# A change to a kernel

A Trainium2 kernel in raw Bass. Each change is traced through the code before it is run; then its result is given, and at the end why.

## The inputs

From the reference program:

~~~python
kernel_name = 'mk_prb_d2_jaxref_r8_c8ced8'
~~~

The reference program's inputs, by name, type and shape:

~~~text
L0_attn_x: float32 [2, 512, 256]
L0_attn_Wq: float32 [256, 128]
L0_attn_Wk: float32 [256, 128]
L0_attn_Wkg1: float32 [256, 16]
L0_attn_Wkg2: float32 [16, 128]
L0_attn_bkg2: float32 [128]
L0_attn_Wv: float32 [256, 256]
L0_attn_Wg: float32 [256, 256]
L0_attn_bg: float32 [256]
L0_attn_Wo: float32 [256, 256]
L0_attn_ln1_w: float32 [256]
L0_attn_ln2_w: float32 [256]
L0_attn_W1: float32 [256, 704]
L0_attn_W3: float32 [256, 704]
L0_attn_W2: float32 [704, 256]
L0_ffn_w_gate_up: float32 [2048, 256]
L0_ffn_w_proj: float32 [256, 1024]
L1_attn_w_qkv: float32 [256, 768]
L1_attn_b_qkv: float32 [768]
L1_attn_w_out: float32 [256, 256]
L1_attn_b_out: float32 [256]
L1_ffn_Wq: float32 [256, 256]
L1_ffn_Wk: float32 [256, 256]
L1_ffn_Wv: float32 [256, 256]
L1_ffn_Wo: float32 [256, 256]
L1_ffn_w_ln1: float32 [256]
L1_ffn_w_ln2: float32 [256]
L1_ffn_Wr: float32 [8, 256]
L1_ffn_Wg: float32 [8, 512, 256]
L1_ffn_Wu: float32 [8, 512, 256]
L1_ffn_Wd: float32 [8, 256, 512]
~~~

## The kernel

This version passes the check below. Parts that the changes do not touch are left out, as marked.

~~~python
import math
import numpy as np
import concourse.bass as bass
from concourse import mybir
from concourse.alu_op_type import AluOpType as ALU
F32 = mybir.dt.float32
F32R = mybir.dt.float32r
BF16 = mybir.dt.bfloat16
I32 = mybir.dt.int32
U32 = mybir.dt.uint32
ACT = mybir.ActivationFunctionType
AX = mybir.AxisListType
P = 128
D = 256
KC = D // P
CH = 512
NC = 2
TPC = CH // P
NT = NC * TPC
# ... lines 20 to 24 left out
SWO = [sum(SW[:i]) for i in range(6)]
SWH = sum(SW)
NE = 8
# ... lines 28 to 48 left out
BLOCKS = 2 * NC * CH // P + NE - 1
ROW = D + 2
EW = 3072
NWB = 4
NXG = 4
ROUTE = [("tri", P), ("ones", P), ("carry", NE * NT), ("blocks", BLOCKS), ("ln2", D)]
CONST = [("ident", P), ("sel", 8 * P), ("selt", 15 * H), ("rope", TPC * 8), ("iota", 8), ("one", 2), ("mask", P)]
class Tally:
    def __init__(self, sem, order):
        self.sem, self.order, self.n = sem, order, 0
    def tick(self, key):
        self.n += 1
        known = self.order.setdefault(key, self.n)
        assert known == self.n, (key, known, self.n)
        return self.sem, 1
    def upto(self, key):
        return self.sem, self.order.get(key, 1)
def build(nc, orders, w_pack, t_pack, c_pack, r_pack, e_pack, vec_pack, bias_pack, x_in, out):
    from contextlib import ExitStack
    ctx = ExitStack()
    with ctx:
        tallies = {}
        def tally(name):
            tallies[name] = Tally(ctx.enter_context(nc.semaphore(name)), orders.setdefault(name, {}))
            return tallies[name]
        def sem(name):
            return ctx.enter_context(nc.semaphore(name))
# ... lines 76 to 96 left out
        X = sb("X", [NT, D], F32)
        rows = sb("rows", [NT, ROW], F32)
        XN = rows[:, :, 0:D]
        XA = sb("XA", [NT, D], F32)
        XTh = sb("XTh", [KC, NC * CH], F32R)
        XTl = sb("XTl", [KC, NC * CH], F32R)
        x1_at = cursor[0]
        X1h = sb("X1h", [KC, NC * CH], F32R)
        X1l = sb("X1l", [KC, NC * CH], F32R)
        NSTG = 3
        stg = sb("stg", [NSTG, STG], F32)
        mlp_at = cursor[0]
# ... lines 109 to 116 left out
        i8 = sb("i8", [TPC, 8], U32)
        region = cursor[0]
        def plan(items, start):
            o, made = start, {}
            for name, shape, dt in items:
                made[name] = at(name, shape, dt, o)
                o += size(shape, dt)
                assert o <= limit, (name, o, limit)
            return made, o
        r0, o = plan([("VTh", [2, NC * CH], F32R), ("VTl", [2, NC * CH], F32R), ("U", [3, CH], F32),
                      ("S", [2, CH], F32), ("QS", [2, CH], F32)], region)
        ffw_at = o
        m0, o = plan([("wgu", [KC, 2048], F32R), ("wpr", [8, D], F32R)], o)
        m1, _ = plan([("w1h", [2, SWH], F32R), ("w1l", [2, SWH], F32R), ("w3h", [2, SWH], F32R),
                      ("w3l", [2, SWH], F32R)], ffw_at)
        qka_at = o
        m2, o = plan([("QT", [NC * CH], F32), ("KT", [NC * CH], F32), ("AT", [NC * CH], F32)], o)
        m3, _ = plan([("w2h", [6, D], F32R), ("w2l", [6, D], F32R)], qka_at)
# ... lines 135 to 139 left out
        m4, o = plan(names0 + [("sel", [8, P], F32R), ("selt", [15 * H], F32), ("KGh", [CH], F32R), ("KGl", [CH], F32R),
                      ("sq", [1, CH], F32), ("acc", [2, CH], F32)], o)
        m5, o1 = plan([("OT", [2, CH], F32), ("otok", [TPC, D], F32), ("cen", [TPC, D], F32)], proj_w_at)
        assert o1 <= o_w_at
        m6, o2 = plan([("wf", [2, CH], F32), ("wb", [CH], BF16), ("ab", [2, CH], BF16), ("sgn", [2, CH], BF16),
                       ("ms", [2, CH], BF16), ("wq", [2, CH], BF16)], o)
        L0 = {**r0, **m0, **m1, **m2, **m3, **m4, **m5, **m6}
        slot_at = [region + 32768, region]
        stacks = []
        for s in range(2):
            q, o = plan([(f"Qs{s}", [H, CH], BF16), (f"Ks{s}", [H, CH], BF16)], slot_at[s])
            stacks.append((q[f"Qs{s}"], q[f"Ks{s}"]))
        qkv_w, _ = plan([("qkv0h", [2 * 768], F32R), ("qkv0l", [2 * 768], F32R), ("qkv1h", [2 * 768], F32R),
                         ("qkv1l", [2 * 768], F32R)], slot_at[1])
        l1, o = plan([("Va0", [NT, H, 17], F32), ("Va1", [NT, H, 17], F32)], region + 65536)
        l1b, o1 = plan([("PTb", [4, 1280], F32), ("lgT", [CH], F32), ("lgs", [TPC, 8], F32),
                        ("Osb", [CH], F32), ("mtok", [TPC, 12], BF16), ("mT", [2, CH], BF16),
                        ("route", [sum(n for _, n in ROUTE)], F32), ("blank", [ROW], F32), ("choice", [NT, 2], F32),
                        ("share", [2, NT], F32), ("hot", [2, NE, NT], F32), ("both", [NE * NT], F32),
                        ("upto", [NE * NT], F32), ("before", [NE * NT], F32), ("place", [2, NE, NT], F32),
                        ("counts", [4, NE], F32), ("within", [BLOCKS, NE], F32), ("owner", [BLOCKS], F32),
                        ("owner_i", [BLOCKS], I32), ("slot", [2, NT], F32), ("slot_i", [2, NT], U32)], o)
        l1a, _ = plan([("P3", [2, 3, 4, CH], BF16)], o)
        l1c, o2 = plan([("qkt", [3, CH], F32), ("rr", [2, CH], F32), ("rt", [2, 32, 4], F32)], mlp_at)
# ... lines 164 to 170 stand in the diff
        moe.update(m)
        m, _ = plan([("wb3", [EW], F32)], region + 65536)
# ... lines 173 to 178 stand in the diff
        CONSTS = 16 * (len(CONST) + 2)
        Wh, Wl = {}, {}
        for n in ("kg1", "q", "k", "v", "g", "kg2", "o"):
            Wh[n], Wl[n] = L0[n + "h"], L0[n + "l"]
        for n in ("w1", "w3", "w2"):
            Wh[n], Wl[n] = L0[n + "h"], L0[n + "l"]
# ... lines 185 to 189 left out
            a = t[:]
            return a if len(a.shape) == 2 else a.rearrange("p a b -> p (a b)")
        def wv(t, n):
# ... lines 193 to 198 stand in the diff
        s_stg = [sem(f"stage{i}_loaded") for i in range(NSTG)]
        s_wf = [sem("ternary0_loaded"), sem("ternary1_loaded")]
# ... lines 201 to 213 stand in the diff
        mm = tally("products_done")
        w_split = tally("weights_split")
        xn_ready = tally("normed_ready")
# ... lines 217 to 219 left out
        dproj = tally("projection_taken")
# ... lines 221 to 260 left out
        blank_set = tally("blank_row_set")
        mixed = tally("choices_marked")
        placed = tally("slots_ready")
        share_set = tally("row_shares_set")
        bxh = tally("block_rows_turned")
        bgate = tally("block_gate")
# ... lines 267 to 272 stand in the diff
            first[u] = len(steps)
            n = FF_STEPS if u[0] == "ff" else 6
            steps += [(u, m, n) for m in range(n)]
        def steps_of(u):
            return [s for s in range(len(steps)) if steps[s][0] == u]
        FF = [s for c in range(NC) for s in steps_of(("ff", c))]
        SWS = [s for c in range(NC) for s in steps_of(("sw", c))]
# ... lines 280 to 287 left out
        N_GLA = NC * H
        ff_slot = {4 + int(1.5 * s): s for s in FF}
        later = {11: [("ot", 0, 0)], 19: [("ot", 0, 1)], 35: [("ot", 1, 1)]}
# ... lines 291 to 304 left out
        ORDER = [("norm", 0, 0), ("norm", 0, 1), ("tr", 0), ("norm", 1, 0), ("norm", 1, 1), ("cast",), ("proj", 0), ("tr", 1),
                 ("z", 0)] + early(0) + [("e1", 0), ("proj", 1), ("sp", 0)] + early(1)
# ... lines 307 to 309 left out
        later[0] = [("sp", 1)]
        for c in range(NC):
# ... lines 312 to 314 left out
        for i in range(N_GLA + 4):
# ... lines 316 to 334 left out
            if i - 1 in ff_slot and ff_slot[i - 1] == FF[-1]:
                ORDER += [("out", s) for s in FF[-LAG:]] + [("ss", NC - 1)]
# ... lines 337 to 344 left out
        TAIL = [[("otok", 1, 0)], [("otok", 1, 1)], [("gn", 1, 0)], [("gn", 1, 1)], [("gn", 1, 2)], [("got", 1, 0)], [("got", 1, 1)],
                [("wo", 1, 0)], [("wo", 1, 1)], [("rms", 1, 0)], [("xat", 1, 0)], [("xat", 1, 1)],
                [("ln", 0, 1)], [("l1", 0, "x1", 0), ("l1", 0, "x1", 1)]]
# ... lines 348 to 362 left out
        ORDER += [("hm", SWS[-1])] + [("l1", 0, "xt", 0), ("l1", 0, "xt", 1)] + [("out", s) for s in SWS[-LAG:]]
        NORM_1 = [("ln", 1, 0), ("ln", 1, 1), ("l1", 1, "x1", 0), ("l1", 1, "x1", 1), ("l1", 1, "xt", 0), ("l1", 1, "xt", 1)]
# ... lines 365 to 367 left out
        N_TILES = 2 * NT
# ... lines 369 to 382 left out
        after = {}
        for n in range(4):
            a, c = branch(n)
            at0 = H * n + 21
            chain = [("at", n, 0), ("at", n, 1), ("wout", n, 0), ("wout", n, 1)]
# ... lines 388 to 422 left out
        for i in range(BLOCKS):
            if i + 1 < BLOCKS:
                ORDER.append(("bx", i + 1))
            ORDER.append(("gu", i))
            if i >= 1:
# ... lines 428 to 433 stand in the diff
            return 6 + i if last else 7
        def part3(u, part):
            return L1["P3"][:, u // TPC % 2, part, :, u % TPC * P:(u % TPC + 1) * P]
# ... lines 437 to 442 left out
        tri, ones_m = L1["route"][:, 0:P], L1["route"][:, P:2 * P]
        carry = L1["route"][:, 2 * P:2 * P + NE * NT]
        block_no = L1["route"][:, 2 * P + NE * NT:2 * P + NE * NT + BLOCKS]
        ln2_row = L1["route"][:, 2 * P + NE * NT + BLOCKS:2 * P + NE * NT + BLOCKS + D]
        def raw_half(i, half):
            return wb[i % NWB][:, half * KC * EI:(half + 1) * KC * EI].rearrange("p (k n) -> p k n", k=KC)
# ... lines 449 to 455 left out
        def _(sp):
            sp.dma_start(X[:, 0:TPC, :], x_in[0].rearrange("(t p) d -> p t d", p=P)).then_inc(s_x[0], 16)
# ... lines 458 to 465 left out
            sp.dma_start(X[:, TPC:NT, :], x_in[1].rearrange("(t p) d -> p t d", p=P)).then_inc(s_x[1], 16)
# ... lines 467 to 478 left out
                sp.dma_start(L0["wf"][:, i % 2, :], t_pack[:, p * CH:(p + 1) * CH]).then_inc(s_wf[i % 2], 16)
            for j in range(n0, LAST_JOB["qkv0"] + 1):
                load(j)
            sp.wait_ge(*y.upto(SWS[-1]))
            sp.dma_start(L1["route"][:], r_pack).then_inc(s_route, 16)
            sp.wait_ge(*blank_set.upto("rows"))
            sp.dma_start(sorted_rows.rearrange("(b p) d -> p b d", p=P),
                         L1["blank"][:].unsqueeze(1).broadcast_to([P, BLOCKS, ROW])).then_inc(s_blank, 16)
            def write_pieces(at_):
                sp.wait_ge(*p_l.upto(4 * at_ + 3))
                for pc in range(3):
                    sp.dma_start(pieces[PN[at_], pc].rearrange("(b r) t -> r b t", r=P), L1["P3"][:, at_ % 2, pc])\
                        .then_inc(s_pw[PN[at_]], 16)
            write_pieces(0)
# ... lines 493 to 503 left out
            for it in ORDER:
                if it[0] == "stk":
                    _, n, half, j, g = it
# ... lines 507 to 519 left out
            def block_weights(i):
                if i >= NWB:
                    sp.wait_ge(*by.upto(i - NWB))
                elif i == 0:
                    sp.wait_ge(*placed.upto("owner"))
                    sp.wait_ge(*mm.upto(("st", 3 * H - 1, 2)))
                elif i == 2:
                    sp.wait_ge(*w_split.upto(len(JOBS) - 1))
                elif i == 3:
                    sp.wait_ge(*pv.upto(QUADS - 1))
                e0 = sp.value_load(L1["owner_i"][0:1, i:i + 1], min_val=0, max_val=(NE - 1) * P)
# ... lines 531 to 560 stand in the diff
            def claim(b, who, key):
                if b in held:
                    pe.wait_ge(*held[b][0].upto(held[b][1]))
                held[b] = (who, key)
            def transposes(b, rows, n=TPC):
                for t in range(n):
                    last = nc.tensor.transpose(banks[b][:, t * P:(t + 1) * P], rows(t), ident[:])
# ... lines 568 to 600 left out
            def project(c):
                for k in range(KC):
                    pe.wait_ge(*lo.upto(("x1", 0, c, k)))
                for b, (w, n, col, who, key) in enumerate([
                        ("kg1", P, 0, lo, ("kg", 0, c)), ("q", P, 0, proj, ("q", c)), ("k", P, 0, dproj, ("k", c)),
# ... lines 606 to 610 left out
                for pr in range(2):
                    claim(5 + pr, dproj, ("g", c, pr))
# ... lines 613 to 617 left out
                claim(7, dproj, ("z", c))
# ... lines 619 to 629 left out
            def mlp_in(s, gb, ub):
                (kind, c), m, n = steps[s]
                for b, gate, who in ((gb, True, sgr), (ub, False, hmr)):
# ... lines 633 to 635 left out
                    if kind == "ff":
# ... lines 637 to 643 left out
            def mlp_out(s, yb):
                u, m, n = steps[s]
                kind, c = u
# ... lines 647 to 651 left out
                M = SW[m] if kind == "sw" else P
                if kind == "ff":
# ... lines 654 to 665 left out
            def square_sums(c):
                pe.wait_ge(*accr2.upto(FF_STEPS * (c + 1) - 1))
                claim(4, dproj, ("ss", c))
# ... lines 669 to 672 left out
            def to_tokens(c, pr):
                pe.wait_ge(*ot_copied.upto((c, 1)))
                b = spare(c, pr)
                claim(b, dproj, ("otok", c, pr))
# ... lines 677 to 705 left out
            def qk_project(u):
# ... lines 707 to 712 left out
                claim(u % 2, dproj if a == 0 else qk_act, ("qkt", u))
# ... lines 714 to 791 left out
            def block_transposes(i):
                pe.wait_ge(s_xg[i % NXG], 16 * (i // NXG + 1))
                claim(6, bxh, i)
                for k in range(KC):
                    last = nc.tensor.transpose(banks[6][:, k * P:(k + 1) * P], moe["xg"][:, i % NXG, k * P:(k + 1) * P], ident[:])
                last.then_inc(*mm.tick(("bx", i)))
            def block_in(i):
                xt = moe["xt"][:, i % 2]
                pe.wait_ge(*bxh.upto(i))
                pe.wait_ge(s_wb[i % NWB], 16 * (i // NWB + 1))
# ... lines 802 to 806 left out
            def block_turn(i):
                pe.wait_ge(*bhid.upto(i))
                claim(4, bht, i)
                transposes(4, lambda t: moe["bhm"][:, i % 2, t * P:(t + 1) * P]).then_inc(*mm.tick(("ht", i)))
# ... lines 811 to 817 left out
            for it in ORDER:
# ... lines 819 to 849 left out
                elif op == "wo":
                    _, c, pr = it
# ... lines 852 to 859 left out
                elif op == "l1":
                    _, c, v, k = it
# ... lines 862 to 880 left out
                elif op == "at":
                    _, n, k = it
# ... lines 883 to 885 left out
                elif op == "wout":
                    _, n, pr = it
# ... lines 888 to 895 left out
                    last.then_inc(*mm.tick(("wout", n, pr)))
                elif op == "mt":
                    _, c, k = it
# ... lines 899 to 918 left out
                    nc.tensor.matmul(banks[7][:, 0:NE * NT], ones_m, L1["before"][:], start=False, stop=True,
                                     skip_group_check=True)
# ... lines 921 to 932 left out
        def _(act):
            def link(ins):
                ins.then_inc(*act_chain.tick(act_chain.n))
                act.wait_ge(*act_chain.upto(act_chain.n - 1))
# ... lines 937 to 1021 left out
            for it in ORDER:
# ... lines 1023 to 1032 left out
                elif op == "z":
                    act.wait_ge(*dproj.upto(("z", it[1])))
                    link(nc.scalar.activation(hm[:, 1, :], hm[:, 0, :], ACT.Abs))
                    nc.scalar.activation(hm[:, 1, :], hm[:, 1, :], ACT.Exp, scale=-1.0).then_inc(*decay.tick(("e", it[1])))
                elif op == "e1":
                    act.wait_ge(*dproj.upto(("e1", it[1])))
                    nc.scalar.activation(hm[:, 1, :], hm[:, 1, :], ACT.Ln).then_inc(*decay.tick(("ln", it[1])))
                elif op == "sp":
                    c = it[1]
                    act.wait_ge(*dproj.upto(("sp", c)))
                    nc.scalar.activation(L0["AT"][:, c * CH:(c + 1) * CH], hm[:, 1, :], ACT.Exp, scale=-1.0 / 16)\
                        .then_inc(*decay.tick(("a", c)))
                elif op == "silug":
                    _, c, pr = it
                    act.wait_ge(*dproj.upto(("g", c, pr)))
# ... lines 1048 to 1057 left out
                elif op == "ot":
                    _, c, half = it
# ... lines 1060 to 1066 left out
                elif op in ("got", "xat"):
                    _, c, k = it
                    high(X1h[:, k, c * CH:(c + 1) * CH], spare(c, k), (op, 0, c, k),
                         scale=None if op == "got" else vec[:, 2 + k:3 + k])
                elif op == "l1":
                    _, c, v, k = it
# ... lines 1073 to 1097 left out
                elif op == "at":
                    _, n, k = it
                    c = branch(n)[1]
                    high(XTh[:, k, c * CH:(c + 1) * CH], side(n == 3, k), ("at", n, k))
                elif op == "mt":
                    _, c, k = it
# ... lines 1104 to 1107 left out
                elif op == "rt" and it[2] == 0:
                    act.wait_ge(*dproj.upto(("gap", it[1])))
                    nc.scalar.activation(small[:, 11, 0:TPC], small[:, 10, 0:TPC], ACT.Exp).then_inc(*gate_e.tick(it[1]))
                elif op == "bx":
# ... lines 1112 to 1117 left out
                    nc.scalar.copy(moe["xt"][:, i % 2], banks[6][:, 0:D].rearrange("p (k n) -> p k n", k=KC)).then_inc(*bxh.tick(i))
                elif op == "gu":
# ... lines 1120 to 1123 left out
                    nc.scalar.activation(moe["bsg"][:, i % 2, :], banks[i % 2][:], ACT.Silu).then_inc(*bgate.tick(i))
                elif op == "ht":
# ... lines 1126 to 1129 left out
                    nc.scalar.copy(moe["hT"][:, i % 2, :], banks[4][:]).then_inc(*bht.tick(i))
        @block.vector
        def _(dve):
# ... lines 1133 to 1136 left out
            def link(ins):
                tell(ins)
                told()
# ... lines 1140 to 1165 left out
            def norm_rows(layer, c):
                r1, r2 = small[:, 1, 0:TPC], small[:, 1, TPC:2 * TPC]
                rows = [("xt", XN, r1), ("x1", XA, r2)]
# ... lines 1169 to 1177 left out
            def low(dst, b, hi_t, key, scale=None):
                dve.wait_ge(*hi.upto(key))
                if scale is None:
                    ins = nc.vector.tensor_tensor(dst, banks[b][:], hi_t.bitcast(F32), ALU.subtract)
                else:
                    ins = nc.vector.scalar_tensor_tensor(dst, banks[b][:], scale, hi_t.bitcast(F32), ALU.mult, ALU.subtract)
                ins.then_inc(*lo.tick(key))
            def project(c):
# ... lines 1186 to 1188 left out
                nc.vector.tensor_scalar(L0["KT"][:, cs], banks[2][:], HD ** -0.5, None, ALU.mult).then_inc(*dproj.tick(("k", c)))
                low(L0["VTl"][:, 0, cs], 3, L0["VTh"][:, 0, cs], ("v", 0, c, 0))
                low(L0["VTl"][:, 1, cs], 4, L0["VTh"][:, 1, cs], ("v", 0, c, 1))
            def gate_rows(c, pr):
                dve.wait_ge(*mm.upto(("g", c, pr)))
                t0 = c * TPC + 2 * pr
                nc.vector.tensor_tensor(XA[:, t0:t0 + 2, :], banks[5 + pr][:].rearrange("p (t d) -> p t d", t=2),
                                        bias[:, 0:D].unsqueeze(1).broadcast_to([P, 2, D]), ALU.add)\
                    .then_inc(*dproj.tick(("g", c, pr)))
# ... lines 1198 to 1218 left out
            def mlp(s, ub):
# ... lines 1220 to 1223 left out
                if s == 0:
                    dve.wait_ge(*decay.upto(("a", NC - 1)))
# ... lines 1226 to 1230 left out
            def sum_squares(s):
# ... lines 1232 to 1238 left out
                else:
                    dve.wait_ge(*(accr if pool_sums(s - 1) else accr2).upto(s - 1))
                    ins = nc.vector.tensor_tensor(L0["acc"][:, c, :], L0["acc"][:, c, :], L0["sq"][:, 0, :], ALU.add)
                ins.then_inc(*accr2.tick(s))
            squares_summed = set()
            def ff_out(c):
# ... lines 1245 to 1247 left out
                nc.vector.tensor_scalar(v, banks[4][:, 0:TPC], 1.0 / 1024, EPS_F32, ALU.mult, ALU.add).then_inc(*dproj.tick(("ss", c)))
                dve.wait_ge(*dproj.upto(("ss", c)))
                rsqrt(r, v, TPC, 4)
                for t in range(TPC):
                    g = c * TPC + t
                    nc.vector.scalar_tensor_tensor(X[:, g, :], banks[6 + t // 2][:, t % 2 * D:(t % 2 + 1) * D], r[:, t:t + 1],
                                                   X[:, g, :], ALU.mult, ALU.add).then_inc(*ydone.tick((u, t)))
            def gla_update(i):
                c = i // H
                dve.wait_ge(*mm.upto(("rep", i)))
                if i % H == 0:
                    dve.wait_ge(*decay.upto(("a", c)))
                    dve.wait_ge(*dproj.upto(("k", c)))
# ... lines 1261 to 1269 left out
                nc.vector.tensor_tensor_scan(L0["S"][:, i % 2, :], L0["AT"][:, c * CH:(c + 1) * CH], L0["U"][:, i % 3, :], 0.0,
                                             ALU.mult, ALU.add).then_inc(*sc.tick(i))
            def rows_in(c, pr):
                dve.wait_ge(*mm.upto(("otok", c, pr)))
                nc.vector.tensor_copy(L0["otok"][:, 2 * pr:2 * pr + 2, :].rearrange("p t d -> p (t d)"),
                                      banks[spare(c, pr)][:]).then_inc(*dproj.tick(("otok", c, pr)))
            def group_norm(c, stage):
# ... lines 1277 to 1280 left out
                if stage == 0:
                    for pr in range(2):
                        dve.wait_ge(*dproj.upto(("otok", c, pr)))
# ... lines 1284 to 1318 left out
            def ln2_rows(c):
                r = small[:, 1, 0:TPC]
                dve.wait_ge(s_route, 16)
                for t in range(TPC):
                    g = c * TPC + t
                    ins = nc.vector.scalar_tensor_tensor(XN[:, g, :], XA[:, g, :], r[:, t:t + 1], ln2_row,
# ... lines 1325 to 1333 left out
            def sw_out(c):
                u = ("sw", c)
                for pr in range(2):
                    dve.wait_ge(*y.upto(steps_of(u)[-1]))
                    t0 = c * TPC + 2 * pr
# ... lines 1339 to 1351 left out
            def v_rows(u):
                pr = u // 2
                a, _, t1 = tile(u)
                t0 = t1 - 1
# ... lines 1356 to 1358 left out
                if a == 0:
                    for i in range(2):
                        ins = nc.vector.tensor_tensor(dst[:, i], src[:, i],
# ... lines 1362 to 1367 left out
            def qk_rows(u):
# ... lines 1369 to 1372 left out
                nc.vector.tensor_tensor(q, banks[u % 2][:], bias[:, D:D + 512], ALU.add).then_inc(*dproj.tick(("qkt", u)))
# ... lines 1374 to 1411 left out
            def out_rows(n, pr):
                a, c = branch(n)
                dve.wait_ge(*mm.upto(("wout", n, pr)))
                if a == 0:
                    dve.wait_ge(*x_sum.upto(c))
                t0 = c * TPC + 2 * pr
                src = banks[side(n == 3, pr)][:].rearrange("p (t d) -> p t d", t=2)
                dst, add = ((X, X), (XA, XN))[a]
                nc.vector.tensor_tensor(dst[:, t0:t0 + 2, :], src, add[:, t0:t0 + 2, :], ALU.add)\
                    .then_inc(*dproj.tick(("wout", n, pr)))
            def router_top(c):
                dve.wait_ge(*mm.upto(("lgt", c)))
                nc.vector.tensor_copy(L1["lgs"][:], banks[7][:].rearrange("p (t n) -> p t n", n=P)[:, :, 0:8])\
                    .then_inc(*dproj.tick(("lgt", c)))
                dve.wait_ge(*dproj.upto(("lgt", c)))
# ... lines 1427 to 1429 left out
            def router_index(c):
# ... lines 1431 to 1433 left out
                nc.vector.tensor_tensor(small[:, 10, 0:TPC], m8[:, :, 1], m8[:, :, 0], ALU.subtract).then_inc(*dproj.tick(("gap", c)))
                link(nc.vector.tensor_copy(L1["choice"][:, c * TPC:(c + 1) * TPC, :], i8[:, :, 0:2]))
# ... lines 1436 to 1448 left out
            def count_before():
# ... lines 1450 to 1454 left out
                nc.vector.tensor_tensor(before, upto_, both, ALU.subtract).then_inc(*mixed.tick("before"))
                nc.vector.tensor_copy(rows[:, :, D], L1["share"][:, 0, :]).then_inc(*share_set.tick(0))
            def place_rows():
                dve.wait_ge(*mm.upto("rank"))
                rank, total = banks[7][:, 0:NE * NT], banks[7][:, NE * NT:NE * NT + NE]
                ni, nb, cum, start = (L1["counts"][:, i, :] for i in range(4))
                link(nc.vector.tensor_scalar(ni.bitcast(I32), total, float(P - 1), None, ALU.add))
                link(nc.vector.tensor_single_scalar(ni.bitcast(I32), ni.bitcast(I32), 7, ALU.logical_shift_right))
                link(nc.vector.tensor_copy(nb, ni.bitcast(I32)))
                link(nc.vector.tensor_tensor_scan(cum, ones_m[:, 0:NE], nb, 0.0, ALU.mult, ALU.add))
                tell(nc.vector.tensor_tensor(L1["within"][:], cum.unsqueeze(1).broadcast_to([P, BLOCKS, NE]),
                                             block_no.unsqueeze(2).broadcast_to([P, BLOCKS, NE]), ALU.is_le))
                link(nc.vector.tensor_tensor(start, cum, nb, ALU.subtract))
                pos = L1["place"][:, 1]
                link(nc.vector.scalar_tensor_tensor(pos, start.unsqueeze(2).broadcast_to([P, NE, NT]), float(P),
                                                    rank.rearrange("p (e t) -> p e t", t=NT), ALU.mult, ALU.add))
                tell(nc.vector.tensor_tensor(L1["place"][:, 0], L1["hot"][:, 0], pos, ALU.mult))
                link(nc.vector.tensor_tensor(pos, L1["hot"][:, 1], pos, ALU.mult))
                for j in range(2):
                    tell(nc.vector.tensor_reduce(L1["slot"][:, j, :], L1["place"][:, j].rearrange("p e t -> p t e"), AX.X, ALU.add))
                tell(nc.vector.tensor_reduce(L1["owner"][:], L1["within"][:], AX.X, ALU.add))
# ... lines 1476 to 1479 left out
            for it in ORDER:
                op = it[0]
                if op == "norm":
                    _, c, stage = it
# ... lines 1484 to 1501 left out
                elif op == "z":
# ... lines 1503 to 1506 left out
                    nc.vector.tensor_scalar(hm[:, 0, :], banks[7][:], vec[:, 8:9], None, ALU.add).then_inc(*dproj.tick(("z", c)))
                    dve.wait_ge(*dproj.upto(("z", c)))
                    nc.vector.tensor_scalar(hm[:, 2, :], hm[:, 0, :], -1.0, 0.0, ALU.mult, ALU.max)\
                        .then_inc(*dproj.tick(("neg", c)))
                    gate_rows(c, 0)
                    gate_rows(c, 1)
                elif op == "e1":
                    dve.wait_ge(*decay.upto(("e", it[1])))
                    nc.vector.tensor_scalar(hm[:, 1, :], hm[:, 1, :], 1.0, None, ALU.add).then_inc(*dproj.tick(("e1", it[1])))
                elif op == "sp":
                    dve.wait_ge(*dproj.upto(("neg", it[1])))
                    dve.wait_ge(*decay.upto(("ln", it[1])))
                    nc.vector.tensor_tensor(hm[:, 1, :], hm[:, 1, :], hm[:, 2, :], ALU.add).then_inc(*dproj.tick(("sp", it[1])))
# ... lines 1520 to 1537 left out
                elif op in ("got", "xat"):
                    _, c, k = it
                    cs = slice(c * CH, (c + 1) * CH)
                    low(X1l[:, k, cs], spare(c, k), X1h[:, k, cs], (op, 0, c, k),
                        scale=None if op == "got" else vec[:, 2 + k:3 + k])
                elif op == "wo":
                    _, c, pr = it
                    dve.wait_ge(*mm.upto(("wo", c, pr)))
                    t0 = c * TPC + 2 * pr
                    nc.vector.tensor_tensor(XA[:, t0:t0 + 2, :], banks[spare(c, pr)][:].rearrange("p (t d) -> p t d", t=2),
                                            XN[:, t0:t0 + 2, :], ALU.add).then_inc(*dproj.tick(("wo", c, pr)))
                elif op == "rms":
                    for pr in range(2):
                        dve.wait_ge(*dproj.upto(("wo", it[1], pr)))
# ... lines 1552 to 1556 left out
                elif op == "l1":
                    _, c, v, k = it
# ... lines 1559 to 1576 left out
                elif op == "at":
                    _, n, k = it
# ... lines 1579 to 1581 left out
                elif op == "wout":
                    out_rows(it[1], it[2])
                elif op == "xm":
                    c = it[1]
                    if it[2] == 0:
                        for pr in range(2):
                            dve.wait_ge(*dproj.upto(("wout", c, pr)))
# ... lines 1589 to 1593 left out
                elif op == "mt":
                    _, c, k = it
# ... lines 1596 to 1603 left out
                elif op == "put" and it[1] == 1:
                    dve.wait_ge(s_put[0], 16 * NT)
                    nc.vector.tensor_copy(rows[:, :, D], L1["share"][:, 1, :]).then_inc(*share_set.tick(1))
                elif op == "gu":
# ... lines 1608 to 1610 left out
                    if i >= 2:
                        dve.wait_ge(*mm.upto(("ht", i - 2)))
                    nc.vector.tensor_tensor(moe["bhm"][:, i % 2, :], moe["bsg"][:, i % 2, :], banks[2 + i % 2][:], ALU.mult)\
                        .then_inc(*bhid.tick(i))
# ... lines 1615 to 1624 stand in the diff
                name, c, m, _src = JOBS[j]
                pool.wait_ge(s_stg[j % NSTG], 16 * (j // NSTG + 1))
                h_, l_ = flat(Wh[name])[:, c:c + m], flat(Wl[name])[:, c:c + m]
# ... lines 1628 to 1652 left out
            def mlp(s):
                (kind, c), m, n = steps[s]
                M = SW[m] if kind == "sw" else P
# ... lines 1656 to 1658 left out
                if kind == "ff" and pool_sums(s):
# ... lines 1660 to 1662 left out
                    else:
                        pool.wait_ge(*accr.upto(s - 1))
                        ins = nc.gpsimd.tensor_tensor(L0["acc"][:, c, :], L0["acc"][:, c, :], L0["sq"][:, 0, :], ALU.add)
# ... lines 1666 to 1675 left out
            def rotate(u):
                pool.wait_ge(*dproj.upto(("qkt", u)))
                qv = L1["qkt"][:, u % 3, :].rearrange("p (h d) -> p h d", d=HD)
                wide = lambda lo_, n_: rope[:, u % TPC, lo_:lo_ + n_].unsqueeze(1).broadcast_to([P, 2 * H, n_])
# ... lines 1680 to 1687 left out
            for it in ORDER:
# ... lines 1689 to 1710 left out
                elif op == "xb":
                    c = it[1]
                    pool.wait_ge(*xn_ready.upto((1, c, "xt")))
                    v = X[:, c * TPC:(c + 1) * TPC, :]
                    nc.gpsimd.tensor_tensor(v, v, bias[:, 1024:1280].unsqueeze(1).broadcast_to([P, TPC, D]), ALU.add)\
                        .then_inc(*xbias.tick(c))
                elif op == "ones":
                    if it[1] == 0:
                        pool.wait_ge(*y.upto(SWS[-1]))
                        for a in range(2):
# ... lines 1721 to 1727 stand in the diff
                    else:
                        pool.wait_ge(*mm.upto(("v", N_TILES // 2 - 1)))
                        pool.wait_ge(*xbias.upto(1))
# ... lines 1731 to 1742 left out
                elif op == "xm" and it[2] == 0:
                    c = it[1]
                    for pr in range(2):
                        pool.wait_ge(*dproj.upto(("wout", c, pr)))
                    v = X[:, c * TPC:(c + 1) * TPC, :]
                    nc.gpsimd.tensor_tensor(v, v, XA[:, c * TPC:(c + 1) * TPC, :], ALU.add).then_inc(*x_sum.tick(c))
                elif op == "put":
                    j = it[1]
# ... lines 1751 to 1756 stand in the diff
                            bounds_check=BLOCKS * P - 1, oob_is_err=True).then_inc(s_put[j], 16)
# ... lines 1758 to 1772 stand in the diff
        K, N = w.shape
        kc = (K + P - 1) // P
        o = np.zeros((kc * P, n or N), w.dtype)
        o[:K, :N] = w
        return o.reshape(kc, P, -1).transpose(1, 0, 2).reshape(P, -1)
    by_value = lambda w: w.reshape(w.shape[0], H, HD).transpose(0, 2, 1).reshape(w.shape[0], D)
    seg = {"kg1": rows(f["L0_attn_Wkg1"], P), "q": rows(f["L0_attn_Wq"]), "k": rows(f["L0_attn_Wk"]),
           "v": rows(by_value(f["L0_attn_Wv"])), "g": rows(by_value(f["L0_attn_Wg"])), "kg2": rows(f["L0_attn_Wkg2"]),
           "o": rows(f["L0_attn_Wo"].reshape(H, HD, D).transpose(1, 0, 2).reshape(D, D)),
           "w1": rows(f["L0_attn_W1"]), "w3": rows(f["L0_attn_W3"])}
# ... lines 1783 to 1785 left out
    seg["w2"] = w2.transpose(1, 0, 2).reshape(P, -1)
    qkv = f["L1_attn_w_qkv"].reshape(D, H, 3, HD).transpose(0, 2, 1, 3).reshape(D, 768)
    seg["qkv0"] = rows(qkv)
    seg["qkv1"] = rows(np.concatenate([f["L1_ffn_Wq"].T, f["L1_ffn_Wk"].T, f["L1_ffn_Wv"].T], 1))
    seg["wo0"], seg["wo1"] = rows(f["L1_attn_w_out"]), rows(f["L1_ffn_Wo"].T)
    seg["wr"] = rows(f["L1_ffn_Wr"].T, P)
    for name, n in SEGMENTS:
        assert seg[name].shape == (P, n), (name, seg[name].shape)
    w_pack = np.concatenate([seg[n] for n, _ in SEGMENTS], 1)
    gu = f["L0_ffn_w_gate_up"].reshape(16, P, D).transpose(1, 0, 2).reshape(P, -1)
    pr = f["L0_ffn_w_proj"].reshape(2, P, 1024).transpose(1, 0, 2).reshape(P, -1)
    t_pack = np.concatenate([gu, pr], 1)
    vec = np.zeros((P, 16), np.float32)
    for i, n in enumerate(("L0_attn_ln1_w", "L0_attn_ln2_w", "L1_ffn_w_ln1", "L1_ffn_w_ln2")):
        vec[:, 2 * i:2 * i + 2] = f[n].reshape(2, P).T
    vec[:, 8] = f["L0_attn_bkg2"]
    e_pack = np.concatenate([np.concatenate([rows(f["L1_ffn_Wg"][e].T), rows(f["L1_ffn_Wu"][e].T), rows(f["L1_ffn_Wd"][e].T)], 1)
                             for e in range(NE)], 0)
    b = np.concatenate([f["L0_attn_bg"].reshape(H, HD).T.reshape(-1),
                        f["L1_attn_b_qkv"].reshape(H, 3, HD).transpose(1, 0, 2).reshape(-1), f["L1_attn_b_out"]])
    return w_pack, t_pack, e_pack, vec, np.ascontiguousarray(np.broadcast_to(b, (P, 1280)))
def constants(ln2):
# ... lines 1808 to 1817 left out
    iota = np.broadcast_to(np.arange(8, dtype=np.float32), (P, 8))
    parts = {"ident": ident, "sel": sel.reshape(P, -1), "selt": selt, "rope": rope.reshape(P, -1), "iota": iota,
             "one": np.ones((P, 2), np.float32), "mask": np.where(r[None, :] > r[:, None], NEG, 0.0)}
    c_pack = np.concatenate([parts[n] for n, _ in CONST], 1).astype(np.float32)
    route = {"tri": r[:, None] < r[None, :], "ones": np.ones((P, P)),
             "carry": np.broadcast_to(np.arange(NE * NT) % NT > 0, (P, NE * NT)),
             "blocks": np.broadcast_to(np.arange(BLOCKS), (P, BLOCKS)), "ln2": np.broadcast_to(ln2, (P, D))}
    r_pack = np.concatenate([route[n] for n, _ in ROUTE], 1).astype(np.float32)
    return c_pack, r_pack
def kernel(**inputs):
# ... lines 1828 to 1832 left out
              "bias_pack": bias, "x_in": np.asarray(inputs["L0_attn_x"])}
    arrays = {k: np.ascontiguousarray(v) for k, v in arrays.items()}
    def program(orders):
# ... lines 1836 to 1846 stand in the diff
~~~

## The check

Each version is built for the chip and then run in the instruction-level simulator with its race detector on. The run must end, and the outputs must be finite and agree with the reference within bounds. A version can fail by a data race, a semaphore race, a deadlock, NaN or inf, wrong values, a read of memory that it has not written, or a refusal by the build. The simulator fills memory that was never written with NaN and refuses most reads of bytes that still belong to an earlier tile. The race detector takes semaphore waits and drains, with what follows from them, as order. Queue order serves between TensorE's matmuls and transposes, except in the row-tile case below; on another engine it does not order a compute instruction's write after an earlier compute instruction's read, whatever the distance. It also counts as data races, when nothing orders them, two engines on one PSUM bank and 32-partition quadrant, reads included; two matmuls from different row tiles of one tiling mode into one bank and quadrant; and two Pool instructions in which different Q7 cores both read or both write the same 16 partitions, the cores being counted from each operand's start partition. A wait on an engine's compute instruction covers its earlier compute instructions. Most reads of SBUF or PSUM bytes last written under another tensor's name are refused, padding included.

## Change 1, to the kernel above

~~~diff
--- before.py
+++ after.py
@@ -164,7 +164,7 @@
         wo_w, _ = plan([("wo0h", [512], F32R), ("wo0l", [512], F32R), ("wo1h", [512], F32R), ("wo1l", [512], F32R),
                         ("wrh", [256], F32R), ("wrl", [256], F32R)], x1_at)
         pta, _ = plan([("PTa", [4, 1280], F32)], mlp_at)
-        moe, o = plan([("wb0", [EW], F32), ("wb1", [EW], F32), ("xg", [NXG, ROW], F32), ("ys", [2, D], F32)], slot_at[0])
+        moe, o = plan([("wb0", [EW], F32), ("wb1", [EW], F32), ("xg", [NXG, ROW], F32)], slot_at[0])
         assert o <= slot_at[0] + 32768
         m, o = plan([("wb2", [EW], F32)], x1_at + 10240)
         assert o <= mlp_at
@@ -173,6 +173,8 @@
         moe.update(m)
         m, o = plan([("bsg", [2, EI], F32), ("bhm", [2, EI], F32), ("hT", [2, EI], F32), ("xt", [2, KC, P], F32)], mlp_at)
         assert o <= mlp_at + 20480
+        moe.update(m)
+        m, _ = plan([("yt", [2, NT, D], F32), ("ys", [NXG, D], F32)], region + 82944)
         moe.update(m)
         wb = [moe[f"wb{i}"] for i in range(NWB)]
         L1 = {**l1, **l1a, **l1b, **l1c, **pta}
@@ -193,6 +195,7 @@
             return flat(t).rearrange("p (k n) -> p k n", n=n)
         banks = [ctx.enter_context(nc.psum_tensor(f"bank{i}", [P, CH], F32)) for i in range(8)]
         pieces = nc.dram_tensor("pieces", [4, 3, 512, CH], BF16).ap()
+        results = nc.dram_tensor("results", [(2 * NT + 1) * P, D], F32).ap()
         sorted_rows = nc.dram_tensor("sorted_rows", [BLOCKS * P, ROW], F32).ap()
         s_const = sem("constants_loaded")
         s_x = [sem("x0_loaded"), sem("x1_loaded")]
@@ -201,13 +204,14 @@
         s_pw = [sem(f"pieces{n}_written") for n in range(4)]
         s_mrow = [sem("maxima_rows0_placed"), sem("maxima_rows1_placed")]
         s_stack = [[sem(f"stack{i}_half{j}_loaded") for j in range(2)] for i in range(2)]
-        s_out = sem("residual_written")
+        s_out = sem("output_written")
         s_route = sem("routing_constants_loaded")
         s_blank = sem("blank_rows_written")
         s_put = [sem("first_choice_rows_put"), sem("second_choice_rows_put")]
         s_wb = [sem(f"block_weights{i}_loaded") for i in range(NWB)]
         s_xg = [sem(f"block_rows{i}_loaded") for i in range(NXG)]
-        s_add = sem("block_added_to_output")
+        s_res = [sem(f"block_result{i}_put") for i in range(NXG)]
+        s_yt = [sem(f"results{i}_loaded") for i in range(NT // 2)]
         dve_chain = tally("dve_chain")
         act_chain = tally("act_chain")
         pool_chain = tally("pool_chain")
@@ -267,6 +271,7 @@
         bhid = tally("block_hidden")
         bht = tally("block_hidden_turned")
         by = tally("block_result")
+        summed = tally("output_summed")
         units = [("ff", c) for c in range(NC)] + [("sw", c) for c in range(NC)]
         steps, first = [], {}
         for u in units:
@@ -428,6 +433,7 @@
                 ORDER.append(("dn", i - 1))
             ORDER.append(("ht", i))
         ORDER.append(("dn", BLOCKS - 1))
+        ORDER += [("sum", h) for h in range(NT // 2)]
         def spare(c, i):
             return 3 if c == 0 else i
         def side(last, i):
@@ -531,30 +537,32 @@
                 sp.dma_start(wb[i % NWB][:], e_pack[bass.ds(e0, P), :]).then_inc(s_wb[i % NWB], 16)
             def block_rows(i):
                 if i >= NXG:
-                    sp.wait_ge(s_add, 16 * (i - NXG + 1))
+                    sp.wait_ge(s_res[i % NXG], 16 * (i // NXG))
                 elif i == 0:
                     for j in range(2):
                         sp.wait_ge(s_put[j], 16 * NT)
                 sp.dma_start(moe["xg"][:, i % NXG, :], sorted_rows[i * P:(i + 1) * P, :]).then_inc(s_xg[i % NXG], 16)
-            def residual(c):
-                for pr in range(2):
-                    sp.wait_ge(*dproj.upto(("wout", 2 + c, pr)))
-                sp.dma_start(out[c * CH:(c + 1) * CH, :].rearrange("(t p) d -> p t d", p=P),
-                             X[:, c * TPC:(c + 1) * TPC, :]).then_inc(s_out, 16)
-            for i in range(2):
+            for i in range(NWB - 1):
                 block_weights(i)
                 block_rows(i)
-            block_weights(2)
-            block_rows(2)
-            block_rows(3)
-            residual(0)
-            block_weights(3)
-            residual(1)
-            for i in range(NXG, BLOCKS):
+            block_rows(NXG - 1)
+            block_weights(NWB - 1)
+            for i in range(NWB, BLOCKS):
+                block_weights(i)
                 block_rows(i)
-                block_weights(i)
-            sp.wait_ge(s_out, 2 * 16)
-            sp.wait_ge(s_add, BLOCKS * 16)
+            for i in range(NXG):
+                sp.wait_ge(s_res[i], 16 * ((BLOCKS - 1 - i) // NXG + 1))
+            for h in range(NT // 2):
+                for j in range(2):
+                    r0 = (j * NT + 2 * h) * P
+                    sp.dma_start(moe["yt"][:, j, 2 * h:2 * h + 2, :], results[r0:r0 + 2 * P, :].rearrange("(t p) d -> p t d", p=P))\
+                        .then_inc(s_yt[h], 16)
+            for h in range(NT // 2):
+                sp.wait_ge(*summed.upto(h))
+                c, t0 = h // 2, h % 2 * 2 * P
+                sp.dma_start(out[c, t0:t0 + 2 * P, :].rearrange("(t p) d -> p t d", p=P), X[:, 2 * h:2 * h + 2, :])\
+                    .then_inc(s_out, 16)
+            sp.wait_ge(s_out, 16 * (NT // 2))
         @block.tensor
         def _(pe):
             held = {}
@@ -1615,10 +1623,18 @@
                 elif op == "dn":
                     i = it[1]
                     dve.wait_ge(*mm.upto(("dn", i)))
-                    if i >= 2:
-                        dve.wait_ge(s_add, 16 * (i - 1))
-                    nc.vector.tensor_scalar(moe["ys"][:, i % 2, :], banks[5 + 2 * (i % 2)][:, 0:D],
+                    if i >= NXG:
+                        dve.wait_ge(s_res[i % NXG], 16 * (i // NXG))
+                    nc.vector.tensor_scalar(moe["ys"][:, i % NXG, :], banks[5 + 2 * (i % 2)][:, 0:D],
                                             moe["xg"][:, i % NXG, D:D + 1], None, ALU.mult).then_inc(*by.tick(i))
+                elif op == "sum":
+                    h = it[1]
+                    x = X[:, 2 * h:2 * h + 2, :]
+                    for pr in range(2):
+                        dve.wait_ge(*dproj.upto(("wout", 2 + h // 2, pr)))
+                    dve.wait_ge(s_yt[h], 32)
+                    link(nc.vector.tensor_tensor(x, x, moe["yt"][:, 0, 2 * h:2 * h + 2, :], ALU.add))
+                    nc.vector.tensor_tensor(x, x, moe["yt"][:, 1, 2 * h:2 * h + 2, :], ALU.add).then_inc(*summed.tick(h))
         @block.gpsimd
         def _(pool):
             def split_job(j):
@@ -1721,7 +1737,7 @@
                             nc.gpsimd.memset(L1[f"Va{a}"][:, :, :, HD:HD + 1], 1.0).then_inc(*ones_set.tick("v" if a else "v0"))
                         pool.wait_ge(*ones_set.upto("v"))
                         nc.gpsimd.memset(L1["blank"][:, 0:D + 1], 0.0).then_inc(*blank_set.tick("zero"))
-                        nc.gpsimd.iota(L1["blank"][:, D + 1:D + 2].bitcast(I32), [[0, 1]], base=NT * P, channel_multiplier=1)\
+                        nc.gpsimd.iota(L1["blank"][:, D + 1:D + 2].bitcast(I32), [[0, 1]], base=2 * NT * P, channel_multiplier=1)\
                             .then_inc(*blank_set.tick("rows"))
                         nc.gpsimd.iota(rows[:, :, D + 1].bitcast(I32), [[P, NT]], base=0, channel_multiplier=1)\
                             .then_inc(*blank_set.tick("tokens"))
@@ -1751,6 +1767,11 @@
                     pool.wait_ge(*placed.upto("rank"))
                     pool.wait_ge(*share_set.upto(j))
                     pool.wait_ge(s_blank, 16)
+                    if j == 1:
+                        pool.wait_ge(s_put[0], 16 * NT)
+                        nc.gpsimd.iota(rows[:, :, D + 1].bitcast(I32), [[P, NT]], base=NT * P, channel_multiplier=1)\
+                            .then_inc(*blank_set.tick("second"))
+                        pool.wait_ge(*blank_set.upto("second"))
                     for g in range(NT):
                         nc.gpsimd.indirect_dma_start(
                             sorted_rows, bass.IndirectOffsetOnAxis(ap=L1["slot_i"][:, j, g:g + 1], axis=0), rows[:, g, :], None,
@@ -1758,15 +1779,10 @@
                 elif op == "dn":
                     i = it[1]
                     pool.wait_ge(*by.upto(i))
-                    if i == 0:
-                        pool.wait_ge(s_out, 2 * 16)
-                    else:
-                        pool.wait_ge(s_add, 16 * i)
                     pool.wait_ge(s_xg[i % NXG], 16 * (i // NXG + 1))
                     nc.gpsimd.indirect_dma_start(
-                        out, bass.IndirectOffsetOnAxis(ap=moe["xg"][:, i % NXG, D + 1:D + 2].bitcast(U32), axis=0),
-                        moe["ys"][:, i % 2, :], None, bounds_check=(NT + 1) * P - 1, oob_is_err=True,
-                        compute_op=ALU.add).then_inc(s_add, 16)
+                        results, bass.IndirectOffsetOnAxis(ap=moe["xg"][:, i % NXG, D + 1:D + 2].bitcast(U32), axis=0),
+                        moe["ys"][:, i % NXG, :], None, bounds_check=(2 * NT + 1) * P - 1, oob_is_err=True).then_inc(s_res[i % NXG], 16)
 def pack_inputs(inp):
     f = {k: np.asarray(v) for k, v in inp.items()}
     def rows(w, n=None):
@@ -1836,11 +1852,11 @@
         nc = _bacc.Bacc("TRN2", target_bir_lowering=False, num_devices=1)
         args = {k: nc.dram_tensor(k, list(v.shape), mybir.dt.from_np(v.dtype), kind="ExternalInput").ap()
                 for k, v in arrays.items()}
-        o = nc.dram_tensor("out", [(NT + 1) * P, D], F32, kind="ExternalOutput").ap()
+        o = nc.dram_tensor("out", [NC, CH, D], F32, kind="ExternalOutput").ap()
         build(nc, orders, out=o, **args)
         return nc
     orders = {}
     program(orders)
     nc = program(orders)
     r = _run(nc, [arrays], core_ids=[0])
-    return r.results[0]["out"][:NT * P].reshape(NC, CH, D)
+    return r.results[0]["out"]
~~~

### Trace

1. The hunks, in order.
- a. `ys` leaves the plan at `slot_at[0]`.
- b. New plan at `region + 82944`: `yt` [2, NT, D] and `ys` [NXG, D], both F32.
- c. New DRAM tensor `results`, (2·NT+1)·P = 2176 rows.
- d. `s_add` is replaced by `s_res[0..3]`; `s_yt[0..3]` and tally `summed` are new; ORDER gains ("sum", 0..3).
- e. SP: `block_rows` waits on `s_res`; `residual` is removed; the loop after the prologue now issues weights before rows; `yt` loads and `out` stores are added.
- f. DVE "dn": waits on `s_res`, writes `ys` slot i % 4. New DVE "sum".
- g. Pool: blank index base becomes 2048; a second iota into `rows[:, :, D+1]` before put 1.
- h. Pool "dn": plain scatter into `results`; the waits on `s_out` and `s_add` go.
- i. `out` becomes [NC, CH, D].

Constants: NT = 8, BLOCKS = 16 + 8 − 1 = 23, ROW = 258. H = 16, from `Va` [NT, H, 17] and D = 256.

2. Where do `yt` and `ys` lie? Offsets from `region`, padding of `size` not printed.
- `Va0`, `Va1`: 8·16·17·4 = 8704 each, 65536 to 82944. So 82944 is the start of `l1b` and `l1a`.
- `yt`: 16384 bytes, 82944 to 99328. `ys`: 4096 bytes, 99328 to 103424.
- `l1b`: `PTb` 20480 bytes, 82944 to 103424; `lgT` starts at 103424.
- `P3`: 24576 bytes, 82944 to 107520.

Both new tensors fall inside `PTb` and `P3`. `route`, `owner_i` and `slot_i` lie above. `wb3` ends at 77824. The end, 103424, is below the end of `l1b`, so the `plan` assert holds.

3. Is the first `ys` write ordered after the last `PTb` read? DVE "dn" 0 waits `mm.upto(("dn", 0))`. The Trainium skill, PSUM page, states that matmuls start and complete in program order, so earlier PE reads of `PTb` are covered provided the attention items precede the block items in ORDER; the block loop and, after it, the "sum" items are the last parts appended. The printed `P3` reader is the `write_pieces` DMA, signalled on `s_pw`; its waiters are left out, and the printed lines show no conflict. `yt` is written later, after SP has waited on all `s_res`, which follow every `by` tick.

4. `s_res` counts on SP. Slot 0 serves blocks 0, 4, …, 20 (six), slot 1 six, slot 2 six (up to 22), slot 3 five (up to 19).
- `block_rows(4)` waits `s_res[0] >= 16`, the scatter of block 0. That scatter reads the index column of `xg` slot 0 and followed `by.upto(0)`, which covers the DVE share read and, through `mm`, the PE transposes.
- `block_rows(13)` waits `s_res[1] >= 48`: blocks 1, 5, 9. `block_rows(22)` waits `s_res[2] >= 80`: blocks 2 to 18.
- Final waits, 16·((22 − i)//4 + 1): 96, 96, 96, 80, equal to the totals.

Can two scatters be in flight on one semaphore? Scatter i waits `by.upto(i)`, and DVE "dn" i waited `s_res[i % 4] >= 16*(i // 4)`. One DMA per semaphore at a time, so each wait has one meaning.

5. Deadlock? SP order: weights 0, rows 0, weights 1, rows 1, weights 2, rows 2, rows 3, weights 3, then weights i, rows i. Weights 4 waits `by(0)`, which needs rows 0 to 1 and weights 0 to 1 at most, all issued. Rows i+1, needed by ("bx", i+1), waits on block i−3, whose ("dn", i−3) stands earlier in ORDER. No cycle forms. PE ORDER handling of "sum" is left out; the printed chains are `elif` tests.

6. The second iota. It overwrites `rows[:, :, D+1]`, read by the eight put-0 DMAs; `pool.wait_ge(s_put[0], 16 * NT)` is the full count 128. `pool.wait_ge(*blank_set.upto("second"))` precedes the put-1 DMAs. DVE writes column D only, different bytes. Tick order on `blank_set` is one Pool program order, identical in both builds.

7. Does every `results` row that `yt` reads get written? First-choice rows carry index g·128 + p in 0 to 1023, second-choice rows 1024 to 2047. Each is placed in one slot of `sorted_rows` and scattered once. The loads read r0 = (j·8 + 2h)·128 for 256 rows: h = 0 gives 0 and 1024; h = 3 gives 768 to 1023 and 1792 to 2047. All written. `s_yt[h]` gets two DMAs and the wait is 32, the full count.

8. Blank rows. They carry index 2048 + p, where p is the position in the block, so indices are unique within one scatter and at most 2175, the bounds check. Across blocks they repeat. There are 23·128 = 2944 slots and 2048 real rows, so 896 blank rows, whatever the routing.

9. What orders two scatters that both hold blank rows? The old code had `pool.wait_ge(s_add, 16 * i)`, serialising every scatter; that wait is removed. Remaining waits for scatter i: `by.upto(i)` and `s_xg`. These carry `s_res[i % 4]`, the completion of scatter i−4. Does the PE path add more? `mm ("dn", i)` follows ("bx", i+1), which waited `s_xg` for rows i+1, which waited scatter i−3. For i = 22 there is no ("bx", 23), and ("bx", 22) carries scatter 18. Scatters i−1 and i−2 are ordered with scatter i by nothing. The Trainium skill, DMA page, states that two DMAs through one queue are not ordered in their writes.

10. Do two neighbouring blocks share a blank position? The experts use Σ⌈count/128⌉ blocks. Partial blocks have blanks at the tail positions, always including p = 127, and unused blocks at the end are wholly blank. With about 256 rows per expert, each takes two or three blocks and the sum is typically near 20, leaving blocks 20 to 22 blank. Scatters 21 and 22 then both write `results` rows 2048 to 2175 unordered. If instead all 23 blocks are used, all eight experts have partial blocks, and any expert with one or two blocks puts two partial blocks within distance two; 8 × 3 = 24 exceeds 23, so beyond the first expert's freedom such a pair is very probable. If the detector takes the whole `results` pattern as footprint, scatters 0 and 1 already collide. This is a write-after-write on DRAM with no order.

11. "sum". It waits `dproj ("wout", 2 + h//2, pr)` for the DVE writes of X, then `s_yt`. `link` orders the two adds on `x`; both inputs start at partition 0. SP waits `summed.upto(h)`; h = 3 gives c = 1, t0 = 256, X tiles 6 and 7, matching tokens 768 to 1023. The same waits guarded `residual`, and values equal residual plus both scaled results. Final `s_out` wait is 64 for four stores.

12. Weighing. The build has no evident obstacle, counts agree, and values would be right because rows 2048 upward are never read. The one fault found is the unordered overlap of adjacent scatters on the blank rows of `results`, which the race detector should report regardless of timing. The doubt is whether it tracks indirect destinations. The forecast is a data race in the "dn" scatters.

Verdict before the run: it fails with a data race (chance of passing: 30 in 100).

### Result

The version failed with a data race.

~~~text
RaceCondition: Single-core race (core 0)
WRITE(results) without proper synchronization with prior op WRITE(results) that updates block_result3_put to 80, but this WRITE only waited on block_result3_put >= 64. Both are SDMA packets (numbered per (queue, engine) ring, over the whole run, in the order their producers registered them): prior is packet #35 on SWDGE queue 0 (qPoolDynamic) engine 8; current is packet #36 on SWDGE queue 0 (qPoolDynamic) engine 8: same ring (engine 8), but no packet from #35 up to (not including) #36 carries DMB or WB, and a bit on the later packet itself orders nothing before it. Remedy: DMB or WB on the ear [cut]
Prior Instruction I-9409 :  PL DMACopy out=[dt.float32@results_set:[[256, 2176], [1, 256]]] in=[dt.float32@ys_172_set+768:[[1024, 128], [1, 256]], dt.uint32@xg_164_set+1031:[[1032, 128], [1, 1]], R[Pool_val_2175_9407]] queue=qPoolDynamic mode=Copy oob_is_err=True cce_op=AluOpType.bypass single_packet=False ant_dge_precooked=False  update:S[block_result3_put]+=16
Current Instruction I-9414 :  PL DMACopy out=[dt.float32@results_set:[[256, 2176], [1, 256]]] in=[dt.float32@ys_172_set:[[1024, 128], [1, 256]], dt.uint32@xg_164_set+257:[[1032, 128], [1, 1]], R[Pool_val_2175_9412]] queue=qPoolDynamic mode=Copy oob_is_err=True cce_op=AluOpType.bypass single_packet=False ant_dge_precooked=False  update:S[block_result0_put]+=16
~~~

## Trying a fix

Step 9 found this. The prior write is scatter 19, whose `s_res[3]` reaches 80; the current one is scatter 20 from `ys` slot 0, where only scatter 16's 64 is known. The repair gives Pool a wait on scatter i-1's full count; the message's remedy is cut.

~~~diff
--- before.py
+++ after.py
@@ -1780,4 +1780,6 @@
                     i = it[1]
                     pool.wait_ge(*by.upto(i))
+                    if i >= 1:
+                        pool.wait_ge(s_res[(i - 1) % NXG], 16 * ((i - 1) // NXG + 1))
                     pool.wait_ge(s_xg[i % NXG], 16 * (i // NXG + 1))
                     nc.gpsimd.indirect_dma_start(
~~~

Scatter 20 now waits `s_res[3] >= 80`, and every scatter follows its predecessor, so blank rows cannot be written by two at once, whatever the routing. The separate `results`, four `ys` slots and final sums stay. The next increment of each awaited semaphore comes from scatter i+3, issued after the wait, and scatter i-1 is already issued, so neither a semaphore race nor a deadlock arises. The remaining risk is a hidden fault in the `yt` loads or sums. Chance of passing: 90 in 100.

The patched version passed the check.

The run confirms that ordering each scatter after the one before closes the race, with no second fault behind it; the patched version was not run on a chip. It cures the fault but orders more than needed: scatters with no shared blank row are serialised too, so the overlap between scatters that the change opened is given up. Distinct blank indices per block could keep it, but one `blank` tile is broadcast to every block, so that would need an index column per block, more rows in `results` and a wider bounds check. "only scatter 16's 64 is known" is false: 64 on `s_res[3]` is scatter 15's.

## Why change 1 failed

The rule comes from the Trainium skill, "DMA: Bandwidth & Descriptors": one queue does not order two DMAs' writes, and only the full completion semaphore does. The original kernel shared blank indices too, protected by `pool.wait_ge(s_add, 16 * i)`, which the change removed.

Only the checker objects: the `yt` loads read rows 0 to 2047, so the contested rows reach no output (not run on a chip).

The trace in hindsight. Step 9 decided it, with step 8.

- Step 9, "Scatters i−1 and i−2 are ordered with scatter i by nothing": false for i−2 where i is 2 to 20. ORDER puts ("dn", i) after ("bx", i+2), whose rows waited on scatter i−2. There only i−1 is unordered.
- Step 10, "within distance two": at distance two only the pairs 19 with 21 and 20 with 22 are unordered. Steps 9 and 10 also leave out a pair at distance three: scatter 22 is unordered with 19, whose count of 80 only SP awaits, after the block loop.
- Step 5, "rows 0 to 1": ("dn", 0) follows ("bx", 2), so rows 0 to 2, all issued.

Step 10 guessed the routing; the reported pair is 19 and 20. Step 3 rested on left-out lines. Scatters 0 and 1 were just as unordered and were not the pair reported, which fits a detector that follows the actual indices; the patched version orders every pair and so does not test it. No second fault was named.

To carry over. When a change removes the wait that serialised indirect scatters into one DRAM tensor, list the destination indices of every pair left in flight together, padding rows included. A dump index shared by two scatters that no wait orders is an unordered write-after-write even if nothing reads it.
